# A change to a kernel

A Trainium2 kernel in Tile. Each change is traced through the code before it is run; then its result is given, and at the end why.

## The reference

~~~python
import numpy as np
import jax
import jax.numpy as jnp
def _softmax(x, axis=-1):
    return jax.nn.softmax(x, axis=axis)
def _gelu(x):
    return jax.nn.gelu(x, approximate=True)
def _silu(x):
    return jax.nn.silu(x)
def _sigmoid(x):
    return jax.nn.sigmoid(x)
def _layernorm(x, axis=-1, eps=1e-05):
    m = jnp.mean(x, axis=axis, keepdims=True)
    v = jnp.var(x, axis=axis, keepdims=True)
    return (x - m) / jnp.sqrt(v + eps)
def _scatter_add(tgt, idx, src, axis=0):
    return tgt.at[idx].add(src)
def _segment_sum(src, seg, n):
    return jax.ops.segment_sum(src, seg, n)
kernel_name = 'mk_xattn_ffn_d1_seqx_r4_453614'
def setup_inputs(seed: int=0):
    np.random.seed(seed)
    _w = jnp.asarray
    def _rec_inputs():
        import jax
        import jax.numpy as jnp
        _rk = jax.random.key(seed)
        x = -0.000125 + 0.9999 * jax.random.normal(jax.random.fold_in(_rk, 1), (8, 512, 512), jnp.float32)
        _lenS = 512 - jax.random.randint(jax.random.fold_in(_rk, 7), (8,), 0, max(1, 512 // 4) + 1, jnp.int32)
        _lenS2 = 64 - jax.random.randint(jax.random.fold_in(_rk, 8), (8,), 0, max(1, 64 // 4) + 1, jnp.int32)
        _ctx_2048P = jax.random.normal(jax.random.fold_in(_rk, 11), (8, 16, 512), jnp.float32)
        _ctx_2048c = jax.random.dirichlet(jax.random.fold_in(_rk, 511), 0.3 * jnp.ones((16,), jnp.float32), (8, 64))
        _ctx_2048t = jnp.einsum('bsk,bkd->bsd', _ctx_2048c, _ctx_2048P)
        _ctx_2048t = _ctx_2048t * jax.lax.rsqrt(jnp.mean(jnp.square(_ctx_2048t)) + 1e-12) * 0.953939
        ctx_2048 = -0.000514642 + 1.00011 * (_ctx_2048t + 0.3 * jax.random.normal(jax.random.fold_in(_rk, 611), (8, 64, 512), jnp.float32))
        _validS = jnp.arange(512)[None, :] < _lenS[:, None]
        _validS2 = jnp.arange(64)[None, :] < _lenS2[:, None]
        _causal = jnp.tril(jnp.ones((512, 512), dtype=bool))
        mask_BxS2_bk0 = jnp.logical_not(jnp.broadcast_to(_validS2[:, :], (8, 64)))
        return (x, ctx_2048, mask_BxS2_bk0)
    x, ctx_2048, mask_BxS2_bk0 = _rec_inputs()
    def _L0_xattn_setup():
        import jax, jax.numpy as jnp
        import numpy as np
        key = jax.random.key(seed)
        k1, k2, k3 = jax.random.split(key, 3)
        B, S, D, M = (8, 512, 512, 128)
        hidden_states = jax.random.normal(k1, (B, S, D), dtype=jnp.float32)
        memory_tokens = jax.random.normal(k2, (B, M, D), dtype=jnp.float32)
        memory_mask = jax.random.randint(k3, (B, M), 0, 2).astype(jnp.bool_)
        return {'hidden_states': hidden_states, 'memory_tokens': memory_tokens, 'memory_mask': memory_mask}
    _L0_xattn_all = _L0_xattn_setup()
    _L0_xattn_in = {k: v for k, v in _L0_xattn_all.items() if k in ()}
    del _L0_xattn_all
    def _L0_ffn_setup():
        import jax, jax.numpy as jnp
        import numpy as np
        EPS = 1e-08
        def _rmsnorm(x, g):
            return g * (x * jax.lax.rsqrt(jnp.mean(x * x, axis=-1, keepdims=True) + EPS))
        def _act_quant(x):
            scale = 127.0 / jnp.clip(jnp.max(jnp.abs(x), axis=-1, keepdims=True), 0.0001, None)
            y = jnp.clip(jnp.round(x * scale), -128, 127) / scale
            return x + jax.lax.stop_gradient(y - x)
        def _ternary_quant(w):
            s = jnp.mean(jnp.abs(w))
            wq = jnp.round(jnp.tanh(w / (s + EPS))) * jnp.arctanh(s)
            return w + jax.lax.stop_gradient(wq - w)
        def _linear_bit(x, w, g):
            xq = _act_quant(_rmsnorm(x, g))
            wq = _ternary_quant(w)
            return jnp.einsum('bsd,od->bso', xq, wq)
        key = jax.random.key(seed)
        k = jax.random.split(key, 4)
        B, S, D, H = (4, 512, 512, 2048)
        std_up = float(np.sqrt(2.0 / (D + H)))
        std_dn = float(np.sqrt(2.0 / (H + D)))
        return {'x': jax.random.normal(k[0], (B, S, D), dtype=jnp.float32), 'w1': jax.random.normal(k[1], (H, D), dtype=jnp.float32) * std_up, 'g1': jnp.ones((D,), dtype=jnp.float32), 'w2': jax.random.normal(k[2], (H, D), dtype=jnp.float32) * std_up, 'g2': jnp.ones((D,), dtype=jnp.float32), 'w3': jax.random.normal(k[3], (D, H), dtype=jnp.float32) * std_dn, 'g3': jnp.ones((H,), dtype=jnp.float32)}
    _L0_ffn_all = _L0_ffn_setup()
    _L0_ffn_in = {k: v for k, v in _L0_ffn_all.items() if k in ('w1', 'g1', 'w2', 'g2', 'w3', 'g3')}
    del _L0_ffn_all
    return {'x': x, 'ctx_2048': ctx_2048, 'mask_BxS2_bk0': mask_BxS2_bk0, 'L0_ffn_w1': _L0_ffn_in['w1'], 'L0_ffn_g1': _L0_ffn_in['g1'], 'L0_ffn_w2': _L0_ffn_in['w2'], 'L0_ffn_g2': _L0_ffn_in['g2'], 'L0_ffn_w3': _L0_ffn_in['w3'], 'L0_ffn_g3': _L0_ffn_in['g3']}
def reference(x, ctx_2048, mask_BxS2_bk0, L0_ffn_w1, L0_ffn_g1, L0_ffn_w2, L0_ffn_g2, L0_ffn_w3, L0_ffn_g3):
    import jax
    import jax.numpy as jnp
    def _L0_xattn_ref(hidden_states, memory_tokens, memory_mask):
        import jax, jax.numpy as jnp
        import numpy as np
        B, S, D = hidden_states.shape
        scale = 1.0 / jnp.sqrt(jnp.asarray(D, hidden_states.dtype))
        scores = jnp.einsum('bsd,bmd->bsm', hidden_states, memory_tokens) * scale
        neg_inf = jnp.asarray(-1e+30, scores.dtype)
        scores = jnp.where(memory_mask[:, None, :], scores, neg_inf)
        attn = jax.nn.softmax(scores, axis=-1)
        readout = jnp.einsum('bsm,bmd->bsd', attn, memory_tokens)
        valid_b = jnp.any(memory_mask, axis=-1)
        out = jnp.where(valid_b[:, None, None], readout, jnp.zeros_like(readout))
        return out
    def _L0_ffn_ref(x, w1, g1, w2, g2, w3, g3):
        import jax, jax.numpy as jnp
        import numpy as np
        EPS = 1e-08
        def _rmsnorm(x, g):
            return g * (x * jax.lax.rsqrt(jnp.mean(x * x, axis=-1, keepdims=True) + EPS))
        def _act_quant(x):
            scale = 127.0 / jnp.clip(jnp.max(jnp.abs(x), axis=-1, keepdims=True), 0.0001, None)
            y = jnp.clip(jnp.round(x * scale), -128, 127) / scale
            return x + jax.lax.stop_gradient(y - x)
        def _ternary_quant(w):
            s = jnp.mean(jnp.abs(w))
            wq = jnp.round(jnp.tanh(w / (s + EPS))) * jnp.arctanh(s)
            return w + jax.lax.stop_gradient(wq - w)
        def _linear_bit(x, w, g):
            xq = _act_quant(_rmsnorm(x, g))
            wq = _ternary_quant(w)
            return jnp.einsum('bsd,od->bso', xq, wq)
        swish = jax.nn.silu(_linear_bit(x, w1, g1))
        x_v = _linear_bit(x, w2, g2)
        h = swish * x_v
        return _linear_bit(h, w3, g3)
    x = x + _L0_xattn_ref(_layernorm(x, axis=-1), ctx_2048, mask_BxS2_bk0)
    x = x + _L0_ffn_ref(_layernorm(x, axis=-1), L0_ffn_w1, L0_ffn_g1, L0_ffn_w2, L0_ffn_g2, L0_ffn_w3, L0_ffn_g3)
    return x
_drawn_inputs = setup_inputs
def setup_inputs(seed=0):
    import zlib
    import numpy as np
    out = dict(_drawn_inputs(seed))
    spreads = {'L0_ffn_g1': (1.0, 0.2), 'L0_ffn_g2': (1.0, 0.2), 'L0_ffn_g3': (1.0, 0.2)}
    factors = {}
    for name, (base, spread) in spreads.items():
        noise = np.random.default_rng([zlib.crc32(name.encode()), seed]).standard_normal(out[name].shape)
        drawn = base * np.exp(spread * noise) if base else spread * noise
        out[name] = jnp.asarray(drawn.astype(out[name].dtype))
    for name, factor in factors.items():
        out[name] = (out[name] * factor).astype(out[name].dtype)
    return out
~~~

## The kernel

This version passes the check below. Parts that the changes do not touch are left out, as marked.

~~~python
import base64
import zlib
from array import array
from contextlib import ExitStack
import concourse.bass as bass
import concourse.tile as tile
from concourse import mybir
from concourse._compat import with_exitstack
from concourse.masks import make_identity
F32 = mybir.dt.float32
F16 = mybir.dt.float16
I32 = mybir.dt.int32
I16 = mybir.dt.int16
U8 = mybir.dt.uint8
AF = mybir.ActivationFunctionType
ALU = mybir.AluOpType
AX = mybir.AxisListType
P = 128
LN_EPS = 1e-5
EPS = 1e-8
NEG = -1e30
LN2 = 0.6931471805599453
PE, DVE, ACT, POOL, DMA = "PE", "DVE", "ACT", "POOL", "DMA"
class Buffer:
    def __init__(self, plan, pool, tag, shape, dtype, bufs, name, bound):
        self.make = lambda: pool.tile(shape, dtype, tag=tag, name=name, bufs=bufs)
        self.ap, self.name = None, name
        self.tag = tag if bound else None
        if bound:
            plan.slots[tag] = bufs
        self.writes, self.reads = [], []
        self.ops = []
    def __call__(self):
        if self.ap is None:
            self.ap = self.make()
        return self.ap
class Plan:
    SLOT, PATIENCE, IN_FLIGHT = 200, 100, 8
    LANDS, TABLE, COOLS, WARMS = 910, 1283, 1500, 3000
    TURNS = 6
    MOVES = ()
    LOOSE = {"mm"}
    PRICE = {PE: 0, DVE: 4, ACT: 2, POOL: 1, DMA: 0}
    LAGS = {
        PE: {PE: 3, DVE: 200, ACT: 200, POOL: 200, DMA: 150},
        DVE: {PE: 176, DVE: 127, ACT: 160, POOL: 155, DMA: 150},
        ACT: {PE: 180, DVE: 110, ACT: 143, POOL: 130, DMA: 150},
        POOL: {PE: 150, DVE: 74, ACT: 61, POOL: 88, DMA: 100},
        DMA: {PE: 35, DVE: 0, ACT: 0, POOL: 0, DMA: 100},
    }
    def __init__(self):
        self.ops, self.slots, self.buffers = [], {}, []
    def buffer(self, pool, tag, shape, dtype, bufs, name, bound=True):
        b = Buffer(self, pool, tag, shape, dtype, bufs, name, bound)
        self.buffers.append(b)
        return b
    def view(self, make, name):
        b = Buffer(self, None, None, None, None, 1, name, False)
        b.make = make
        self.buffers.append(b)
        return b
    def op(self, engine, cost, run, writes, reads, table=None, other=()):
        me = len(self.ops)
        deps = set()
        pair = lambda x: x if isinstance(x, tuple) else (x, None)
        meets = lambda a, b: a is None or b is None or a == b
        for b, part in map(pair, reads):
            deps.update(o for q, o in b.writes if meets(part, q))
            b.reads.append((part, me))
            b.ops.append(me)
        for b, part in map(pair, writes):
            deps.update(o for q, o in b.writes + b.reads if meets(part, q) and o != me)
            b.writes.append((part, me))
            b.ops.append(me)
        tiles = {id(b): b for b, _ in map(pair, [*writes, *reads])}.values()
        self.ops.append(Op([(engine, cost, run), *other], deps, [b for b in tiles if b.tag], table))
        for d in deps:
            self.ops[d].users.append(me)
        return me
# ... lines 80 to 91 left out
        run = Schedule(self)
        open_ops = {}
        def opens(i):
            open_ops[i] = [run.ready(i, way) for way in range(len(ops[i].ways))]
# ... lines 96 to 123 left out
        for _ in ops:
# ... lines 125 to 143 left out
    def replay(self, sequence, ways):
        run = Schedule(self)
        for i in sequence:
            if not run.add(i, ways[i]):
                return None
        return run
    def backward(self, run):
        ops = self.ops
        heirs = {id(run.before[id(b)]): b for b in self.buffers if run.before.get(id(b))}
        top = max(run.ends)
        late = [0] * len(ops)
        busy = {e: [] for e in (PE, DVE, ACT, POOL, DMA, None)}
        def latest(engine, at, cost):
            k = 0
            for k, (begin, end) in enumerate([*busy[engine], (-1e9, -1e9)]):
                if begin >= at:
                    continue
                if end <= at - cost:
                    break
                at = min(at, begin)
            busy[engine].insert(k, (at - cost, at))
            return at - cost
# ... lines 166 to 181 left out
        run = self.forward(weight, bias)
# ... lines 183 to 194 left out
    def order(self):
        run = self.known() or self.new()
        self.plan = run.ways, run.starts, run.ends, run
        return sorted(range(len(self.ops)), key=lambda o: (run.starts[o], o)), run.ways
    def known(self):
        codes = array("H", zlib.decompress(base64.b85decode("".join(ORDER.split()))))
        if len(codes) != len(self.ops):
            return None
        ways = [0] * len(codes)
        for c in codes:
            ways[c >> 2] = c & 3
        return self.replay([c >> 2 for c in codes], ways)
# ... lines 207 to 210 left out
        for turn in range(self.TURNS):
# ... lines 212 to 214 left out
        run, weight = best
# ... lines 216 to 220 left out
        def rnd(n):
            nonlocal seed
            seed = (seed * 1103515245 + 12345) & 0x7FFFFFFF
            return (seed >> 8) % n
# ... lines 225 to 242 left out
class Schedule:
    def __init__(self, plan):
        self.plan = plan
        n = len(plan.ops)
        self.ways, self.begins, self.starts, self.ends = ([None] * n for _ in range(4))
        self.free = dict.fromkeys((PE, DVE, ACT, POOL, DMA), 0)
        self.landing, self.wires, self.table, self.cold = [], 0, None, plan.WARMS
        self.slots = {t: [None] * k for t, k in plan.slots.items()}
        self.todo = {id(b): len(set(b.ops)) for b in plan.buffers}
        self.from_, self.until, self.before = {}, {}, {}
    def vacant(self, tag):
        return sorted(
            (self.until[id(b)] if b else 0, k)
            for k, b in enumerate(self.slots[tag]) if b is None or self.todo[id(b)] == 0
        )
    def ready(self, i, way):
        ops, engine = self.plan.ops, self.plan.ops[i].ways[way][0]
        lags = self.plan.LAGS
        return max(
            (self.ends[d] + lags[ops[d].ways[self.ways[d]][0]][engine] for d in ops[i].deps),
            default=0,
        )
    def may_issue(self):
        n = self.plan.IN_FLIGHT
        return self.landing[-n] if len(self.landing) >= n else 0
    def add(self, i, way):
        plan = self.plan
        o = plan.ops[i]
        engine, cost, _ = o.ways[way]
        at = max(self.free[engine], self.ready(i, way))
        for b in o.tiles:
            if id(b) not in self.from_:
                got = self.vacant(b.tag)
                if not got:
                    return False
                until, k = got[0]
                self.before[id(b)] = self.slots[b.tag][k]
                self.slots[b.tag][k] = b
                self.from_[id(b)] = until + plan.SLOT
            at = max(at, self.from_[id(b)])
        if engine == DMA:
            at = max(at, self.may_issue())
        begin = at
        if engine == DMA:
            self.free[DMA] = at + cost[0]
            self.wires = max(self.wires, self.free[DMA] + cost[1]) + cost[2]
            end = self.wires + plan.LANDS
            self.landing.append(end)
        else:
            if engine == ACT and o.table and o.table != self.table:
                at += plan.TABLE if self.table else 0
                self.table = o.table
            if engine == PE:
                if at - self.free[PE] > plan.COOLS:
                    self.cold = at + plan.WARMS
                if at < self.cold:
                    cost = min(2 * cost, cost + self.cold - at)
            end = self.free[engine] = at + cost
        self.ways[i], self.begins[i], self.starts[i], self.ends[i] = way, begin, at, end
        for b in o.tiles:
            self.todo[id(b)] -= 1
            self.until[id(b)] = max(self.until.get(id(b), 0), end)
        return True
class Op:
    def __init__(self, ways, deps, tiles, table):
        self.ways, self.deps, self.tiles, self.table, self.users = ways, deps, tiles, table, []
ORDER = """
c$@<O00001
"""
BIG, HI = 8, 1
TURNED = ((0, 1, 2, 3), ())
Z_TURNED = (0, 1, 2, 3)
AHEAD = 0
# ... lines 316 to 329 left out
):
    nc = tc.nc
    B, S, D = x.shape
    M = mem.shape[1]
    H = w1.shape[0]
    NC = S // P
    ND = D // P
    NH = H // P
    HC = 512
    HW = 1024
    NW = H // HW
    NK = 4
    const = ctx.enter_context(tc.tile_pool(name="const", bufs=1))
    big = ctx.enter_context(tc.tile_pool(name="big", bufs=BIG))
    small = ctx.enter_context(tc.tile_pool(name="small", bufs=6))
    fp = ctx.enter_context(tc.tile_pool(name="fp", bufs=2))
    att = ctx.enter_context(tc.tile_pool(name="att", bufs=2))
    ps_mm = ctx.enter_context(tc.tile_pool(name="ps_mm", bufs=3, space=bass.MemoryType.PSUM))
    ps_o = ctx.enter_context(tc.tile_pool(name="ps_o", bufs=1, space=bass.MemoryType.PSUM))
    ps_a = ctx.enter_context(tc.tile_pool(name="ps_a", bufs=1, space=bass.MemoryType.PSUM))
    V, A, G, T, Q = nc.vector, nc.scalar, nc.gpsimd, nc.tensor, nc.sync
    plan = Plan()
    op = plan.op
    def fixed(name, shape, dtype=F32):
        return plan.buffer(const, name, shape, dtype, 1, name, bound=False)
    def few(name, n, key, dtype=F32, bufs=6):
        return plan.buffer(small, name, [P, n], dtype, bufs, f"{name}_{key}", bound=False)
    def bcast(ap, shape):
        return ap.rearrange("p (n o) -> p n o", o=1).broadcast_to(shape)
    def tiny(run, writes, reads, pool=True):
        op(DVE, 70, lambda: run(V), writes, reads,
           other=[(POOL, 170, lambda: run(G))] if pool else ())
    ident, ident_h = fixed("ident", [P, P]), fixed("ident_h", [P, P], F16)
    mean_w, ones = fixed("mean_w", [P, P]), fixed("ones", [1, P])
    neg_half = fixed("neg_half", [P, NC])
    means = fixed("means", [P, 3])
    alpha = fixed("alpha", [P, 3])
    mask_u8 = fixed("mask_u8", [P, B, M], U8)
# ... lines 368 to 370 left out
    w1T, w2T = (
        fixed(name, [P, NK, HC // P * ND, P], F16) for name in ("w1T", "w2T"))
    w3T = fixed("w3T", [P, NH, D], F16)
    def constants():
        op(POOL, 400, lambda: make_identity(nc, ident()), [ident], [])
        op(POOL, 3400,
           lambda: G.dma_start(
               mask_u8().rearrange("p b m -> p (b m)"),
               mask.rearrange("b m -> (b m)").partition_broadcast(P)),
           [mask_u8], [])
        op(DVE, 150, lambda: V.memset(mean_w(), 1.0 / (H * D)), [mean_w], [])
        op(DVE, 150, lambda: V.memset(ones(), 1.0), [ones], [])
        op(DVE, 20, lambda: V.memset(neg_half(), -0.5), [neg_half], [])
        op(DVE, 140, lambda: V.tensor_copy(ident_h(), ident()), [ident_h], [ident])
    def masks():
        keep = plan.buffer(att, "t", [P, B, M], F32, 2, "keep")
        op(DVE, 335, lambda: V.tensor_copy(keep(), mask_u8()), [keep], [mask_u8])
        op(DVE, 335,
           lambda: V.tensor_scalar(mask_bias(), keep(), -NEG, NEG, ALU.mult, ALU.add),
           [mask_bias], [keep])
        op(DVE, 602, lambda: V.tensor_reduce(valid(), keep(), AX.X, ALU.max), [valid], [keep])
    def rsqrt(dst, src, n, writes, reads):
        op(POOL, 300 + 165 * n,
           lambda: G.tensor_tensor(dst(), src(), neg_half()[:, :n], ALU.pow),
           writes, [*reads, neg_half])
    def flip(dst, src, dst_of, src_of, n, rows, name, on_pe):
        if not on_pe:
            op(DMA, (1244, 6, 900 * n * rows // 1024),
               lambda: Q.dma_start_transpose(dst_of(), src_of()), [dst], src if isinstance(src, list) else [src])
            return
        pt = plan.buffer(ps_mm, "mm", [P, n, rows], F16, 3, f"pt_{name}")
        def turn():
            for i in range(n):
                T.transpose(
                    pt()[:, i, :], src_of()[:, i * P : (i + 1) * P], ident_h()[:rows, :rows]
                )
        op(PE, 107 * n, turn, [pt], [*(src if isinstance(src, list) else [src]), ident_h])
        op(DVE, 62 + n * rows * 11 // 21, lambda: V.tensor_copy(dst_of(), pt()), [dst], [pt],
           other=[(ACT, 60 + n * rows * 5 // 6, lambda: A.copy(dst_of(), pt()))])
    raw = {}
    def load_w(i):
        w = (w1, w2, w3)[i]
        def load(k):
            t = raw[i, k]
            if i < 2:
                rows = w[k * (H // NK) : (k + 1) * (H // NK), :]
                Q.dma_start(
                    t().rearrange("p (j d) -> p j d", d=D), rows.rearrange("(j p) d -> p j d", p=P)
                )
            else:
                Q.dma_start(t(), w[k * P : (k + 1) * P, :])
# ... lines 422 to 430 left out
    def measure_w(i):
        pieces = [(k, 0, H) for k in range(NK - 1)]
        pieces += [(NK - 1, at, H // 2) for at in (0, H // 2)]
        part = few("part", NK + 1, i)
        before = [raw[1, k] for k in range(NK // 2)] if i == 2 else []
        pm = plan.buffer(ps_o, "o", [P, 1], F32, 1, f"pm_{i}")
        for n, (k, at, width) in enumerate(pieces):
            t = lambda k=k, at=at, width=width: raw[i, k]()[:, at : at + width]
            if i < 2:
                junk, place = lambda k=k: w2T()[:, k, :, :].rearrange("p r t -> p (r t)"), (w2T, k)
            else:
                junk = lambda k=k: w3T()[:, NK * k : NK * (k + 1), :].rearrange("p n d -> p (n d)")
                place = (w3T, (k,))
            op(ACT, 150 + width * 5 // 6,
               lambda n=n, t=t, junk=junk, width=width: A.activation(
                   junk()[:, :width], t(), AF.Abs, accum_out=part()[:, n : n + 1]),
               [(part, n), place, *before], [raw[i, k]],
               other=[(DVE, 68 + width * 25 // 24,
                       lambda n=n, t=t: V.tensor_reduce(
                           part()[:, n : n + 1], t(), AX.X, ALU.add,
                           apply_absolute_value=True))])
            op(PE, 100,
               lambda n=n: T.matmul(
                   pm(), mean_w(), part()[:, n : n + 1],
                   start=(n == 0), stop=(n == len(pieces) - 1)),
               [pm], [mean_w, (part, n)])
            if at == 0:
                yield
        ws = few("ws", 1, i)
        op(DVE, 70, lambda: V.tensor_scalar(ws(), pm(), EPS, None, ALU.add), [ws], [pm])
        op(DVE, 75, lambda: V.reciprocal(ws(), ws()), [ws], [])
        op(DVE, 70, lambda: V.tensor_copy(means()[:, i : i + 1], pm()), [(means, i)], [pm])
        stat[i] = ws
        yield
    def quantise_w(i):
        ws = stat[i]
        for k in range(NK):
            t = raw[i, k]
            q = place = plan.buffer(fp, "hT", [P, H], F16, 3, f"tq_{i}_{k}")
            op(ACT, 1893,
               lambda t=t, q=q: A.activation(
                   q().bitcast(I16), t(), AF.Tanh, scale=ws()),
               [place], [t, ws])
            op(DVE, 602, lambda q=q: V.tensor_copy(q(), q().bitcast(I16)), [place], [],
               other=[(POOL, 1950,
                       lambda q=q: G.tensor_scalar(
                           q(), q().bitcast(I16), 1.0, 0.0, ALU.mult, ALU.add))])
            if i < 2 and k not in TURNED[i]:
                wT = (w1T, w2T)[i]
                op(DMA, (2140, 6, 1800),
                   lambda k=k, q=q, wT=wT: Q.dma_start_transpose(wT()[:, k, :, :], q()),
                   [(wT, k)], [place])
            elif i < 2:
                pt = plan.buffer(ps_mm, "mm", [P, H], F16, 3, f"pw_{i}_{k}")
                def turn(q=q, pt=pt):
                    for n in range(0, H, P):
                        T.transpose(pt()[:, n : n + P], q()[:, n : n + P], ident_h())
                op(PE, 900, turn, [pt], [place, ident_h])
                wT = (w1T, w2T)[i]
                to = lambda k=k, wT=wT: wT()[:, k, :, :].rearrange("p r t -> p (r t)")
                op(DVE, 1131, lambda to=to, pt=pt: V.tensor_copy(to(), pt()), [(wT, k)], [pt],
                   other=[(ACT, 1770, lambda to=to, pt=pt: A.copy(to(), pt()))])
            else:
                op(DMA, (2140, 6, 1800),
                   lambda k=k, q=q: Q.dma_start_transpose(w3T()[:, :, k * P : (k + 1) * P], q()),
                   [(w3T, k), *((w3T, (j,)) for j in range(NK)),
                    *(raw[1, j] for j in range(NK // 2))], [place])
            yield
    def arctanh(first, last):
        w = last - first
        f = few("at_f", 24, first, bufs=2)
# ... lines 502 to 506 left out
        given = [(means, k) for k in range(first, last)]
        def v(run, reads=(), pool=True):
            if pool:
                tiny(run, [f, n], list(reads))
            else:
                op(DVE, 75, lambda: run(V), [f, n], list(reads))
# ... lines 513 to 541 left out
        tiny(lambda e: e.tensor_scalar(
                 alpha()[:, first:last], c(SER), 1.0 / 127, 0.0, ALU.mult, ALU.add),
             [(alpha, k) for k in range(first, last)], [f])
    xs, mts, att_state, mem_f = {}, {}, {}, {}
    def load_x(b):
        if b % 2 == 0:
            both = plan.buffer(att, "both", [P, D], F32, 1, f"both_{b}")
            op(DMA, (475, 650, 729),
               lambda: Q.dma_start(both(), mem[b : b + 2].rearrange("b m d -> (b m) d")), [both], [])
            mem_f[b] = mem_f[b + 1] = measure_mem(b, both)
        mt = plan.buffer(att, "mem", [P, D], F32, 2, f"mem_{b}")
        for half in range(2):
            op(DMA, (650, 650, 364),
               lambda half=half: Q.dma_start(mt()[half * M : (half + 1) * M, :], mem[b]),
               [(mt, half)], [])
        xt = plan.buffer(big, "big", [P, NC, D], F32, BIG, f"x_{b}")
        view = x[b].rearrange("(p c) d -> p c d", c=NC)
        n = 2 if b == 0 else NC
        for c in range(0, NC, n):
            op(DMA, (475, 650, 2913 * n // NC),
               lambda c=c: Q.dma_start(xt()[:, c : c + n, :], view[:, c : c + n, :]),
               [(xt, c + i) for i in range(n)], [])
        mts[b], xs[b] = mt, xt
    def measure_mem(b, both):
        f = few("mf", 7, b)
        op(DVE, 602,
           lambda: V.tensor_reduce(
               f()[:, 0:1], both(), AX.X, ALU.max, apply_absolute_value=True), [(f, 0)], [both])
        pr = plan.buffer(ps_a, "a", [1, 2, M], F32, 1, f"pam_{b}")
        op(PE, 110,
           lambda: T.transpose(pr().rearrange("p b m -> p (b m)"), f()[:, 0:1], ident()),
           [pr], [(f, 0), ident])
        tops = few("top", 2, b, bufs=2)
        top = lambda: tops()[0:1, :]
        op(DVE, 198, lambda: V.tensor_reduce(top(), pr(), AX.X, ALU.max), [tops], [pr])
        op(DVE, 70, lambda: V.tensor_scalar(top(), top(), 2e-38, None, ALU.max), [tops], [])
        op(DVE, 70,
           lambda: V.tensor_scalar(
               top().bitcast(I32), top().bitcast(I32), 0x7F800000, None, ALU.bitwise_and),
           [tops], [])
        pe = plan.buffer(ps_a, "a", [P, 2], F32, 1, f"pe_{b}")
        op(PE, 250, lambda: T.matmul(pe(), ones(), top(), start=True, stop=True),
           [pe], [ones, tops])
        op(DVE, 71, lambda: V.reciprocal(f()[:, 1:3], pe()), [(f, 1)], [pe])
        op(DVE, 65,
           lambda: V.tensor_scalar(f()[:, 3:5], pe(), float(D) ** -0.5, None, ALU.mult),
           [(f, 2)], [pe])
        op(DVE, 70,
           lambda: V.tensor_tensor(f()[:, 5:7], pe(), valid()[:, b : b + 2], ALU.mult),
           [(f, 3)], [pe, valid])
        return f
    def split_mem(b):
# ... lines 594 to 605 left out
        return ms, mT, f
    def pre(b, tiles=range(NC)):
        xt = xs[b]
        n, lo, hi = len(tiles), tiles[0], tiles[-1] + 1
# ... lines 610 to 618 left out
        at = lambda k: mv()[:, (2 + k) * n : (3 + k) * n]
# ... lines 620 to 655 left out
            def score(c=c, xT=xT):
                for k in range(2 * ND):
                    T.matmul(
                        psc()[:, c, :, :].rearrange("p s m -> p (s m)"),
                        xT()[:, k, :],
                        mT().rearrange("p (s d) m -> p d s m", s=2)[:, k % ND, :, :],
                        start=(k == 0), stop=(k == 2 * ND - 1),
                    )
# ... lines 664 to 666 left out
        part, cost = lambda: sc()[:, lo:hi, :], 62 + 67 * n
# ... lines 668 to 675 left out
        top = lambda: mx()[:, lo:hi]
# ... lines 677 to 682 left out
    post_state, x_sum = {}, {}
    def expo(*batches, tiles=range(NC)):
        n, lo, hi = len(tiles), tiles[0], tiles[-1] + 1
        if lo == 0:
# ... lines 687 to 693 left out
        def run():
            for b in batches:
                A.activation(post_state[b][0]()[:, lo:hi, :], att_state[b][4]()[:, lo:hi, :], AF.Exp)
        op(ACT, (97 + 53 * n) * len(batches), run, [(post_state[b][0], lo) for b in batches],
           [(att_state[b][4], lo) for b in batches], table="exp")
        yield
    def post(b, tiles=range(NC)):
        ms, _, f, _, _, mx = att_state[b]
        pr, ph, pT = post_state[b]
        xt, xf = xs[b], x_sum[b]
        n, lo, hi = len(tiles), tiles[0], tiles[-1] + 1
        rs, part = lambda: mx()[:, NC + lo : NC + hi], lambda: pr()[:, lo:hi, :]
# ... lines 706 to 721 left out
        for c in range(lo, hi, 2):
            po = plan.buffer(ps_mm, "mm", [P, 2, D], F32, 3, f"po_{b}_{c}")
            def read(c=c, po=po):
                for i in range(2):
                    for s in range(2):
                        T.matmul(
                            po()[:, i, :], pT()[:, c + i, :], ms()[:, s, :],
                            start=(s == 0), stop=(s == 1),
                        )
# ... lines 731 to 744 left out
    def quantise_x(b):
        xt, xf = xs[b], x_sum[b]
        for tiles in ((0,), (1,), (2, 3)) if b == 0 else ((0, 1), (2, 3)):
# ... lines 748 to 751 left out
            RR, AM, QS, FAC = range(4)
# ... lines 753 to 757 left out
            )
            zs = []
            for i, c in enumerate(tiles):
                xm = plan.buffer(fp, "xm", [P, 1, D], F32, 3, f"xm_{b}_{c}")
                minus = lambda c=c: xf()[:, NC + c : NC + c + 1]
                op(POOL, 671,
                   lambda c=c, xm=xm, minus=minus: G.tensor_scalar(
                       xm()[:, 0, :], xt()[:, c, :], 1.0, minus(), ALU.mult, ALU.add),
                   [xm], [(xt, c), (xf, NC + c)],
                   other=[(ACT, 613,
# ... lines 768 to 818 left out
            for i, c in enumerate(tiles):
# ... lines 820 to 835 left out
                zT = plan.buffer(fp, "zT", [P, 2 * ND, P], F16, 5, f"zT_{b}_{c}")
                flip(zT, xm, zT, zq, 2 * ND, P, f"z_{b}_{c}", b == 0 and c in Z_TURNED)
                ready[b, c] = (zT, f, lambda i=i, fac=fac: fac()[:, i, :], late)
                yield
    pending = []
    def start_down():
        b, c, hT, f = pending.pop(0)
        po = plan.buffer(ps_o, "o", [P, D], F32, 1, f"pd_{b}_{c}")
        return b, c, hT, f, po
    def down_quarter(state, q):
        b, c, hT, f, po = state
        def run():
            for n in range(q * NH // 4, (q + 1) * NH // 4):
                T.matmul(
                    po(), hT()[:, n * P : (n + 1) * P], w3T()[:, n, :],
                    start=(n == 0), stop=(n == NH - 1),
                )
        op(PE, 864, run, [po], [(hT, q // 2), w3T])
        if q < 3:
            return
        xt = xs[b]
        op(DVE, 663,
           lambda: V.scalar_tensor_tensor(
               xt()[:, c, :], po(), f()[:, 6:7], xt()[:, c, :], ALU.mult, ALU.add),
           [(xt, c)], [po, (f, 6)])
        view = out[b].rearrange("(p c) d -> p c d", c=NC)
        if b == B - 1:
            op(DMA, (475, 650, 730), lambda: Q.dma_start(view[:, c, :], xt()[:, c, :]), [], [(xt, c)])
        elif c == NC - 1:
            op(DMA, (475, 650, 2913), lambda: Q.dma_start(view, xt()), [], [xt])
    begun = {}
    def linear(b, c, g, j):
        zT = ready[b, c][0]
        ps = plan.buffer(ps_mm, "mm", [P, HW], F32, 3, f"p{g}_{b}_{c}_{j}")
        wT = (w1T, w2T)[g]
        def weight(d, k):
            return wT()[:, k, :, :].rearrange("p (r n) t -> p n r t", n=ND)[:, d, :, :]
        def run():
            for d in range(ND):
                for k in range(HW // HC):
                    T.matmul(
                        ps()[:, k * HC : (k + 1) * HC], zT()[:, g * ND + d, :],
                        weight(d, j * HW // HC + k), start=(d == 0), stop=(d == ND - 1),
                    )
        op(PE, 1730, run, [ps], [zT, (wT, 2 * j), (wT, 2 * j + 1)])
        return ps
    def gate(b, c, j):
        if j == 0:
            begun[b, c] = plan.buffer(big, "big", [P, H], F32, BIG, f"h_{b}_{c}")
        h = begun[b, c]
        _, f, fac, _ = ready[b, c]
        ps = linear(b, c, 0, j)
        op(ACT, 998,
           lambda: A.activation(
               h()[:, j * HW : (j + 1) * HW], ps(), AF.Silu, scale=fac()[:, 0:1]),
           [(h, j)], [ps, (f, (3, 0))], table="silu")
    def up(b, c, between):
        _, factors, fac, late = ready[b, c]
        if late:
            late.pop(0)()
        u = f"{b}_{c}"
        f = few("hf", 7, u, bufs=8)
        col = lambda k: f()[:, k : k + 1]
        ahead = (b, c) in begun
        def combine(j):
            h = begun[b, c]
            cols = lambda: h()[:, j * HW : (j + 1) * HW]
            ps = linear(b, c, 1, j)
            op(DVE, 1196,
               lambda: V.scalar_tensor_tensor(
                   cols(), ps(), fac()[:, 1:2], cols(), ALU.mult, ALU.mult),
               [(h, j)], [ps, (factors, (3, 1))])
            sq = plan.buffer(fp, "sq", [P, HW], F16, 1, f"sq_{u}_{j}")
            op(ACT, 1040,
               lambda: A.activation(
                   sq(), cols(), AF.Square, scale=float(H) ** -0.5, accum_out=col(j)),
               [sq, (f, j)], [(h, j)])
            gain = lambda e: e.tensor_tensor(
                cols(), cols(), g3_bc()[:, j * HW : (j + 1) * HW], ALU.mult)
            op(POOL, 2303, lambda: gain(G), [(h, j)], [g3_bc],
               other=[(DVE, 1135, lambda: gain(V))])
        for j in range(NW):
            if not ahead:
                gate(b, c, j)
            between(2 * j)
            combine(j)
            between(2 * j + 1)
        h = begun[b, c]
        tiny(lambda e: e.scalar_tensor_tensor(col(3), col(0), EPS, col(1), ALU.add, ALU.add),
             [(f, 3)], [(f, 0), (f, 1)], pool=False)
        rsqrt(lambda: col(3), lambda: col(3), 1, [(f, 3)], [])
        op(DVE, 2202,
           lambda: V.tensor_reduce(col(2), h(), AX.X, ALU.max, apply_absolute_value=True),
           [(f, 2)], [h])
        op(DVE, 129, lambda: V.tensor_scalar(col(4), col(2), col(3), 1e-4, ALU.mult, ALU.max),
           [(f, 4)], [(f, 2), (f, 3)])
        op(DVE, 75, lambda: V.reciprocal(col(5), col(4)), [(f, 5)], [(f, 4)])
        op(DVE, 70,
           lambda: V.scalar_tensor_tensor(col(5), col(5), 127.0, col(3), ALU.mult, ALU.mult),
           [(f, 5)], [(f, 3)])
        op(POOL, 150, lambda: G.tensor_tensor(col(6), col(4), alpha()[:, 2:3], ALU.mult),
           [(f, 6)], [(f, 4), (alpha, 2)])
        ints = plan.buffer(fp, "hi", [P, H], I16, HI, f"hi_{u}")
        hq = lambda: ints().bitcast(F16)
        op(ACT, 1893, lambda: A.activation(ints(), h(), AF.Copy, scale=col(5)),
           [ints], [h, (f, 5)],
           other=[(DVE, 1135, lambda: V.tensor_scalar(ints(), h(), col(5), None, ALU.mult))])
        op(DVE, 602, lambda: V.tensor_copy(hq(), ints()), [ints], [],
           other=[(POOL, 1950,
                   lambda: G.tensor_scalar(hq(), ints(), 1.0, 0.0, ALU.mult, ALU.add))])
        hT = plan.buffer(fp, "hT", [P, H], F16, 3, f"hT_{u}")
        for j in range(2):
            op(DMA, (1244, 6, 900),
               lambda j=j: Q.dma_start_transpose(
                   hT()[:, j * H // 2 : (j + 1) * H // 2].rearrange("p (n t) -> p n t", t=P),
                   hq()[:, j * H // 2 : (j + 1) * H // 2]),
               [(hT, j)], [ints])
        pending.append((b, c, hT, f))
    def whole(*steps):
        for s in steps:
            for _ in s:
                pass
# ... lines 958 to 961 left out
    for g, src in enumerate((g1, g2)):
        op(DMA, (475, 650, 730), lambda g=g, src=src: Q.dma_start(g_bc()[:, g, :], src.partition_broadcast(P)),
           [(g_bc, g)], [])
# ... lines 965 to 980 left out
    def once(f, *a):
        f(*a)
        yield
    STEPS = {"measure_w": NK + 1, "quantise_w": NK, "pre": 8, "expo": 1, "post": 3, "half": 5, "once": 1}
    jobs = []
    def job(first, last, *gens):
        def chain():
            for g in gens:
                yield from g
        jobs.append([first, last, sum(STEPS[g.__name__] for g in gens), chain()])
# ... lines 991 to 1020 left out
    def half(z):
        for _ in range(5):
            yield next(z, None)
    LAG = 3
# ... lines 1025 to 1042 left out
                quarters += 1
            up(b, c, between)
    while pending:
        state = start_down()
        for q in range(4):
            down_quarter(state, q)
    order, ways = plan.order()
    if DEBUG:
        DEBUG(plan)
# ... lines 1052 to 1054 left out
DEBUG = None
_INS = [
# ... lines 1057 to 1059 left out
_OUTS = [((8, 512, 512), "float32")]
def kernel(**inputs):
# ... lines 1062 to 1068 left out
    for name in _INS:
        a = _np.ascontiguousarray(inputs[name])
        arrays[f"in_{name}_dram"] = a
        args.append(nc.dram_tensor(f"in_{name}_dram", a.shape, _mybir.dt.from_np(a.dtype), kind="ExternalInput").ap())
    for i, (shape, dtype) in enumerate(_OUTS):
        dt = _mybir.dt.from_np(_np.dtype(dtype))
        args.append(nc.dram_tensor(f"out_{i}_dram", shape, dt, kind="ExternalOutput").ap())
# ... lines 1076 to 1080 left out
~~~

## The check

Each version is built for the chip and then run in the instruction-level simulator with its race detector on. The run must end, and the outputs must be finite and agree with the reference within bounds. A version can fail by a data race, a semaphore race, a deadlock, NaN or inf, wrong values, a read of memory that it has not written, or a refusal by the build. The simulator fills memory that was never written with NaN and refuses most reads of bytes that still belong to an earlier tile. Tile gives a tile its slot at its first write; tiles of one tag take their slots in the order in which the code first writes them, while other ready work may be reordered; a deadlock over slots is found when the kernel is built. The race detector takes semaphore waits and drains, with what follows from them, as order. Queue order serves between TensorE's matmuls and transposes, except in the row-tile case below; on another engine it does not order a compute instruction's write after an earlier compute instruction's read, whatever the distance. It also counts as data races, when nothing orders them, two engines on one PSUM bank and 32-partition quadrant, reads included; two matmuls from different row tiles of one tiling mode into one bank and quadrant; and two Pool instructions in which different Q7 cores both read or both write the same 16 partitions, the cores being counted from each operand's start partition. A wait on an engine's compute instruction covers its earlier compute instructions. Most reads of SBUF or PSUM bytes last written under another tensor's name are refused, padding included.

## Change 1, to the kernel above

~~~diff
--- before.py
+++ after.py
@@ -35,12 +35,13 @@
             self.ap = self.make()
         return self.ap
 class Plan:
-    SLOT, PATIENCE, IN_FLIGHT = 200, 100, 8
-    LANDS, TABLE, COOLS, WARMS = 910, 1283, 1500, 3000
+    START, SLOT, PATIENCE, IN_FLIGHT = 570, 200, 100, 8
+    LANDS, TABLE = 910, 1283
+    TICK, FULL = 3413, 1310
     TURNS = 6
     MOVES = ()
     LOOSE = {"mm"}
-    PRICE = {PE: 0, DVE: 4, ACT: 2, POOL: 1, DMA: 0}
+    PRICE = {PE: 0, DVE: 1, ACT: 1, POOL: 0, DMA: 0}
     LAGS = {
         PE: {PE: 3, DVE: 200, ACT: 200, POOL: 200, DMA: 150},
         DVE: {PE: 176, DVE: 127, ACT: 160, POOL: 155, DMA: 150},
@@ -245,8 +246,9 @@
         self.plan = plan
         n = len(plan.ops)
         self.ways, self.begins, self.starts, self.ends = ([None] * n for _ in range(4))
-        self.free = dict.fromkeys((PE, DVE, ACT, POOL, DMA), 0)
-        self.landing, self.wires, self.table, self.cold = [], 0, None, plan.WARMS
+        self.free = dict.fromkeys((PE, DVE, ACT, POOL, DMA), plan.START)
+        self.landing, self.wires, self.table = [], 0, None
+        self.tick, self.work, self.slow = 0, 0, True
         self.slots = {t: [None] * k for t, k in plan.slots.items()}
         self.todo = {id(b): len(set(b.ops)) for b in plan.buffers}
         self.from_, self.until, self.before = {}, {}, {}
@@ -265,6 +267,21 @@
     def may_issue(self):
         n = self.plan.IN_FLIGHT
         return self.landing[-n] if len(self.landing) >= n else 0
+    def matmuls(self, at, cost):
+        size = self.plan.TICK
+        while True:
+            tick = at // size
+            if tick != self.tick:
+                self.slow = tick != self.tick + 1 or self.work < self.plan.FULL
+                self.tick, self.work = tick, 0
+            rate = 2 if self.slow else 1
+            room = (tick + 1) * size - at
+            if cost * rate <= room:
+                self.work += cost
+                return at + cost * rate
+            self.work += room // rate
+            cost -= room // rate
+            at += room
     def add(self, i, way):
         plan = self.plan
         o = plan.ops[i]
@@ -292,12 +309,7 @@
             if engine == ACT and o.table and o.table != self.table:
                 at += plan.TABLE if self.table else 0
                 self.table = o.table
-            if engine == PE:
-                if at - self.free[PE] > plan.COOLS:
-                    self.cold = at + plan.WARMS
-                if at < self.cold:
-                    cost = min(2 * cost, cost + self.cold - at)
-            end = self.free[engine] = at + cost
+            end = self.free[engine] = self.matmuls(at, cost) if engine == PE else at + cost
         self.ways[i], self.begins[i], self.starts[i], self.ends[i] = way, begin, at, end
         for b in o.tiles:
             self.todo[id(b)] -= 1
@@ -309,7 +321,8 @@
 ORDER = """
 c$@<O00001
 """
-BIG, HI = 8, 1
+BIG, XM, BOTH = 9, 2, 1
+LAST = 2
 TURNED = ((0, 1, 2, 3), ())
 Z_TURNED = (0, 1, 2, 3)
 AHEAD = 0
@@ -404,7 +417,7 @@
                 T.transpose(
                     pt()[:, i, :], src_of()[:, i * P : (i + 1) * P], ident_h()[:rows, :rows]
                 )
-        op(PE, 107 * n, turn, [pt], [*(src if isinstance(src, list) else [src]), ident_h])
+        op(PE, 56 * n * rows // P, turn, [pt], [*(src if isinstance(src, list) else [src]), ident_h])
         op(DVE, 62 + n * rows * 11 // 21, lambda: V.tensor_copy(dst_of(), pt()), [dst], [pt],
            other=[(ACT, 60 + n * rows * 5 // 6, lambda: A.copy(dst_of(), pt()))])
     raw = {}
@@ -433,7 +446,6 @@
         pieces += [(NK - 1, at, H // 2) for at in (0, H // 2)]
         part = few("part", NK + 1, i)
         before = [raw[1, k] for k in range(NK // 2)] if i == 2 else []
-        pm = plan.buffer(ps_o, "o", [P, 1], F32, 1, f"pm_{i}")
         for n, (k, at, width) in enumerate(pieces):
             t = lambda k=k, at=at, width=width: raw[i, k]()[:, at : at + width]
             if i < 2:
@@ -449,17 +461,16 @@
                        lambda n=n, t=t: V.tensor_reduce(
                            part()[:, n : n + 1], t(), AX.X, ALU.add,
                            apply_absolute_value=True))])
-            op(PE, 100,
-               lambda n=n: T.matmul(
-                   pm(), mean_w(), part()[:, n : n + 1],
-                   start=(n == 0), stop=(n == len(pieces) - 1)),
-               [pm], [mean_w, (part, n)])
             if at == 0:
                 yield
+        pm = plan.buffer(ps_o, "o", [P, NK + 1], F32, 1, f"pm_{i}")
+        op(PE, 100, lambda: T.matmul(pm(), mean_w(), part(), start=True, stop=True),
+           [pm], [mean_w, part])
+        mean = lambda: means()[:, i : i + 1]
+        op(DVE, 70, lambda: V.tensor_reduce(mean(), pm(), AX.X, ALU.add), [(means, i)], [pm])
         ws = few("ws", 1, i)
-        op(DVE, 70, lambda: V.tensor_scalar(ws(), pm(), EPS, None, ALU.add), [ws], [pm])
+        tiny(lambda e: e.tensor_scalar(ws(), mean(), EPS, 1.0, ALU.add, ALU.mult), [ws], [(means, i)])
         op(DVE, 75, lambda: V.reciprocal(ws(), ws()), [ws], [])
-        op(DVE, 70, lambda: V.tensor_copy(means()[:, i : i + 1], pm()), [(means, i)], [pm])
         stat[i] = ws
         yield
     def quantise_w(i):
@@ -545,7 +556,7 @@
     xs, mts, att_state, mem_f = {}, {}, {}, {}
     def load_x(b):
         if b % 2 == 0:
-            both = plan.buffer(att, "both", [P, D], F32, 1, f"both_{b}")
+            both = plan.buffer(att, "both", [P, D], F32, BOTH, f"both_{b}")
             op(DMA, (475, 650, 729),
                lambda: Q.dma_start(both(), mem[b : b + 2].rearrange("b m d -> (b m) d")), [both], [])
             mem_f[b] = mem_f[b + 1] = measure_mem(b, both)
@@ -580,7 +591,7 @@
                top().bitcast(I32), top().bitcast(I32), 0x7F800000, None, ALU.bitwise_and),
            [tops], [])
         pe = plan.buffer(ps_a, "a", [P, 2], F32, 1, f"pe_{b}")
-        op(PE, 250, lambda: T.matmul(pe(), ones(), top(), start=True, stop=True),
+        op(PE, 110, lambda: T.matmul(pe(), ones(), top(), start=True, stop=True),
            [pe], [ones, tops])
         op(DVE, 71, lambda: V.reciprocal(f()[:, 1:3], pe()), [(f, 1)], [pe])
         op(DVE, 65,
@@ -758,7 +769,7 @@
             )
             zs = []
             for i, c in enumerate(tiles):
-                xm = plan.buffer(fp, "xm", [P, 1, D], F32, 3, f"xm_{b}_{c}")
+                xm = plan.buffer(fp, "xm", [P, 1, D], F32, XM, f"xm_{b}_{c}")
                 minus = lambda c=c: xf()[:, NC + c : NC + c + 1]
                 op(POOL, 671,
                    lambda c=c, xm=xm, minus=minus: G.tensor_scalar(
@@ -838,9 +849,12 @@
                 ready[b, c] = (zT, f, lambda i=i, fac=fac: fac()[:, i, :], late)
                 yield
     pending = []
-    def start_down():
+    n_short = [0]
+    SHORT = [(B - 1, c) for c in range(NC)][NC - LAST :]
+    def start_down(last=False):
         b, c, hT, f = pending.pop(0)
-        po = plan.buffer(ps_o, "o", [P, D], F32, 1, f"pd_{b}_{c}")
+        pool, tag, bufs = (ps_mm, "mm", 3) if last else (ps_o, "o", 1)
+        po = plan.buffer(pool, tag, [P, D], F32, bufs, f"pd_{b}_{c}")
         return b, c, hT, f, po
     def down_quarter(state, q):
         b, c, hT, f, po = state
@@ -863,6 +877,28 @@
             op(DMA, (475, 650, 730), lambda: Q.dma_start(view[:, c, :], xt()[:, c, :]), [], [(xt, c)])
         elif c == NC - 1:
             op(DMA, (475, 650, 2913), lambda: Q.dma_start(view, xt()), [], [xt])
+    def down_last(state):
+        b, c, hT, f, po = state
+        xt = xs[b]
+        view = out[b].rearrange("(p c) d -> p c d", c=NC)
+        for j in range(2):
+            cols = slice(j * D // 2, (j + 1) * D // 2)
+            def run(q, cols=cols):
+                for n in range(q * NH // 2, (q + 1) * NH // 2):
+                    T.matmul(
+                        po()[:, cols], hT()[:, n * P : (n + 1) * P], w3T()[:, n, cols],
+                        start=(n == 0), stop=(n == NH - 1),
+                    )
+            for q in range(2):
+                op(PE, 874, lambda q=q, run=run: run(q), [(po, j)],
+                   [(hT, q), w3T, *([(po, 0)] if j else [])])
+            op(DVE, 396,
+               lambda cols=cols: V.scalar_tensor_tensor(
+                   xt()[:, c, cols], po()[:, cols], f()[:, 6:7], xt()[:, c, cols],
+                   ALU.mult, ALU.add),
+               [(xt, (c, j))], [(xt, c), (po, j), (f, 6)])
+            op(DMA, (475, 650, 400), lambda cols=cols: Q.dma_start(view[:, c, cols], xt()[:, c, cols]),
+               [], [(xt, (c, j))])
     begun = {}
     def linear(b, c, g, j):
         zT = ready[b, c][0]
@@ -894,9 +930,16 @@
         if late:
             late.pop(0)()
         u = f"{b}_{c}"
-        f = few("hf", 7, u, bufs=8)
+        f = few("hf", 8, u, bufs=8)
         col = lambda k: f()[:, k : k + 1]
         ahead = (b, c) in begun
+        halves = (b, c) in SHORT
+        def largest(j):
+            op(DVE, 1135,
+               lambda: V.tensor_reduce(
+                   col(7 - 5 * j), begun[b, c]()[:, j * HW : (j + 1) * HW], AX.X, ALU.max,
+                   apply_absolute_value=True),
+               [(f, 7 - 5 * j)], [(begun[b, c], j)])
         def combine(j):
             h = begun[b, c]
             cols = lambda: h()[:, j * HW : (j + 1) * HW]
@@ -914,6 +957,8 @@
                 cols(), cols(), g3_bc()[:, j * HW : (j + 1) * HW], ALU.mult)
             op(POOL, 2303, lambda: gain(G), [(h, j)], [g3_bc],
                other=[(DVE, 1135, lambda: gain(V))])
+            if halves:
+                largest(j)
         for j in range(NW):
             if not ahead:
                 gate(b, c, j)
@@ -924,9 +969,13 @@
         tiny(lambda e: e.scalar_tensor_tensor(col(3), col(0), EPS, col(1), ALU.add, ALU.add),
              [(f, 3)], [(f, 0), (f, 1)], pool=False)
         rsqrt(lambda: col(3), lambda: col(3), 1, [(f, 3)], [])
-        op(DVE, 2202,
-           lambda: V.tensor_reduce(col(2), h(), AX.X, ALU.max, apply_absolute_value=True),
-           [(f, 2)], [h])
+        if halves:
+            tiny(lambda e: e.tensor_tensor(col(2), col(2), col(7), ALU.max),
+                 [(f, 2)], [(f, 7)])
+        else:
+            op(DVE, 2202,
+               lambda: V.tensor_reduce(col(2), h(), AX.X, ALU.max, apply_absolute_value=True),
+               [(f, 2)], [h])
         op(DVE, 129, lambda: V.tensor_scalar(col(4), col(2), col(3), 1e-4, ALU.mult, ALU.max),
            [(f, 4)], [(f, 2), (f, 3)])
         op(DVE, 75, lambda: V.reciprocal(col(5), col(4)), [(f, 5)], [(f, 4)])
@@ -935,21 +984,37 @@
            [(f, 5)], [(f, 3)])
         op(POOL, 150, lambda: G.tensor_tensor(col(6), col(4), alpha()[:, 2:3], ALU.mult),
            [(f, 6)], [(f, 4), (alpha, 2)])
-        ints = plan.buffer(fp, "hi", [P, H], I16, HI, f"hi_{u}")
+        hT = plan.buffer(fp, "hT", [P, H], F16, 3, f"hT_{u}")
+        if halves:
+            for j in range(2):
+                place = (w1T, n_short[0] + j)
+                q = lambda k=place[1]: w1T()[:, k, : HW // P, :].rearrange("p r t -> p (r t)")
+                ints = lambda q=q: q().bitcast(I16)
+                from_ = lambda j=j: h()[:, j * HW : (j + 1) * HW]
+                op(ACT, 1003,
+                   lambda ints=ints, from_=from_: A.activation(
+                       ints(), from_(), AF.Copy, scale=col(5)), [place], [(h, j), (f, 5)],
+                   other=[(DVE, 602,
+                           lambda ints=ints, from_=from_: V.tensor_scalar(
+                               ints(), from_(), col(5), 1.0, ALU.mult, ALU.mult))])
+                op(DVE, 335, lambda q=q, ints=ints: V.tensor_copy(q(), ints()), [place], [])
+                flip((hT, j), [place], lambda j=j: hT()[:, j * HW : (j + 1) * HW].rearrange(
+                    "p (n t) -> p n t", t=P), q, HW // P, P, f"h_{u}_{j}", True)
+            n_short[0] += 2
+            pending.append((b, c, hT, f))
+            return
+        ints = lambda: h().bitcast(I16)[:, :H]
         hq = lambda: ints().bitcast(F16)
-        op(ACT, 1893, lambda: A.activation(ints(), h(), AF.Copy, scale=col(5)),
-           [ints], [h, (f, 5)],
-           other=[(DVE, 1135, lambda: V.tensor_scalar(ints(), h(), col(5), None, ALU.mult))])
-        op(DVE, 602, lambda: V.tensor_copy(hq(), ints()), [ints], [],
+        op(ACT, 1893, lambda: A.activation(ints(), h(), AF.Copy, scale=col(5)), [h], [(f, 5)])
+        op(DVE, 602, lambda: V.tensor_copy(hq(), ints()), [h], [],
            other=[(POOL, 1950,
                    lambda: G.tensor_scalar(hq(), ints(), 1.0, 0.0, ALU.mult, ALU.add))])
-        hT = plan.buffer(fp, "hT", [P, H], F16, 3, f"hT_{u}")
         for j in range(2):
             op(DMA, (1244, 6, 900),
                lambda j=j: Q.dma_start_transpose(
                    hT()[:, j * H // 2 : (j + 1) * H // 2].rearrange("p (n t) -> p n t", t=P),
                    hq()[:, j * H // 2 : (j + 1) * H // 2]),
-               [(hT, j)], [ints])
+               [(hT, j)], [h])
         pending.append((b, c, hT, f))
     def whole(*steps):
         for s in steps:
@@ -1043,9 +1108,12 @@
                 quarters += 1
             up(b, c, between)
     while pending:
-        state = start_down()
-        for q in range(4):
-            down_quarter(state, q)
+        state = start_down(True)
+        if pending:
+            for q in range(4):
+                down_quarter(state, q)
+        else:
+            down_last(state)
     order, ways = plan.order()
     if DEBUG:
         DEBUG(plan)
~~~

### Trace

1. The diff in order.
 - `Plan`/`Schedule`: `START`, `TICK`, `FULL`, new `PRICE`, new `matmuls`. `COOLS`, `WARMS` and `self.cold` go.
 - Constants: `BIG` 8 to 9, `XM` 2 (was 3), `BOTH` 1, `LAST` 2. `HI` and the tag `hi` go.
 - `flip` and `pe`: only costs.
 - `measure_w`: five matmuls become one into `pm [P, 5]`, tag `o`; the reduce writes `means`, then `ws`.
 - `start_down(True)` takes its PSUM from tag `mm`; `down_last` works in column halves.
 - `up`: `hf` has 8 columns; `largest(j)`; for `SHORT` tiles the quantised values go into `w1T` and are turned on PE; for other tiles `ints` aliases the front of `h`.
 - Final loop: the last tile uses `down_last`.

2. Cost model. `ORDER` is short, so `known()` presumably returns None unless it holds one code per op, and `new()` searches. `matmuls` loop: for `at` 3400, cost 1730, slow, the tick is 0, room 13, work rises by 6, cost becomes 1724, `at` 3413. Even with room 1, where `room // 2` is 0, `at` advances, so it ends. The model only picks an order that respects `deps` and, for each op, one of its ways; Tile makes the semaphores. `forward`, `backward` and `claim` are partly left out, and whether they name `COOLS` is not visible. The printed uses of it are all removed.

3. `measure_w`. Pieces: k 0, 1, 2 with width 2048, and k 3 twice with 1024, five in all, so columns 0..4 of `part` are all written before the matmul, which names `part` whole. `mean_w` is 128x128 and the output is 5 fp32 columns, 20 bytes in one bank. Summing the five columns equals the old accumulation. `tensor_reduce` reads PSUM on DVE. The `tiny` alternative on Pool reads `means` and writes `ws`, both SBUF, so it is legal. Yields: four with `at == 0` and one at the end, matching `NK + 1`. It closes.

4. Space. `BIG` adds 8192 bytes, `hi` gives back 4096, `XM` gives back 2048, and `hf` goes from 28 to 32 bytes: net about 2 KiB. Several tiles are in left-out lines, so the total cannot be formed. PSUM: `mm` is 3 slots of 4 KiB (6 banks), plus `o` and `a`, 8 in all. A `[P, D]` F32 tile under `mm` is 2 KiB and enlarges nothing.

5. `XM` 2: can the slots lock? A group `(2, 3)` needs two `xm` alive together, and two exist. Each is released after its turn into `zT`. The printed part shows no third one needed.

6. In-place quantise. `h` is `[P, 2048]` F32, its I16 view has 4096 elements, and the first 2048 are written. Element k is read at byte 4k and written at byte 2k, so an ascending stream overwrites only bytes already read. The DVE alternative, where the Trainium skill's VectorE page warns of a two-port mode splitting overlapping operands, is dropped; ScalarE alone runs it. The following copy is 2-byte to 2-byte at equal addresses. The transposes read the same tile by name, and `h` keeps its slot until then. No fault here.

7. `down_last`. Half 0 writes columns 0..255 and half 1 columns 256..511 of one bank. Does `start` of half 1 harm half 0? It clears bits, not data, and half 0's sum is complete, since half 1 lists `(po, 0)` as a read. DVE reading half 0 beside PE writing half 1 would be one bank and quadrant. Both are accesses of one tensor, which Tile serialises by bank. The residual `xt` halves are written and stored under their own parts, and their writers depend on `(xt, c)`. Closed by Tile's bank tracking.

8. `largest`: j=0 writes column 7, j=1 column 2, each after `gain` of its half. The max of both goes to column 2 before `col(4)`. Every column is written before it is read.

9. Short tiles. `SHORT` is `[(7, 2), (7, 3)]`. `n_short` is 0 for the first: the places are `(w1T, 0)` and `(w1T, 1)`, and `q` covers `w1T()[:, k, :8, :]`, 1024 F16 values, half of block k. The second uses blocks 2 and 3. `flip` receives `(hT, j)` and `[place]`, makes a `[P, 8, 128]` F16 PSUM tile of 2 KiB, and turns 8 blocks. Shapes agree.

10. Is `w1T` dead when block 0 is overwritten? Its reader is `linear(b, c, 0, j)`, called from `gate`: `[zT, (wT, 2 * j), (wT, 2 * j + 1)]`. For tile (7,2), both gates are recorded before its quantise, so they are ordered ahead. For tile (7,3), `up` does `if not ahead: gate(b, c, j)`, with `ahead = (b, c) in begun`. `begun` is filled only by `gate` at j 0. If no earlier call made gate (7,3), it is recorded after `up(7, 2)` has finished recording, including the writes of blocks 0 and 1.

11. Following that order: the plan takes hazards in record order, so `linear(7, 3, 0, 0)` depends on the writes of `(w1T, 0)` and `(w1T, 1)` and must come after them. It is a properly ordered read of replaced bytes. `weight(d, k)` reads `rearrange("p (r n) t -> p n r t", n=4)[:, d]`, r 0..3, so indices d, 4+d, 8+d, 12+d; indices 0..7 hold activation integers up to 127 instead of ternary weights. Half of each of blocks 0 and 1, that is 512 of the 2048 hidden units, gets a wrong gate.

12. Could a left-out line call the gate early? `between` and `during` are partly left out. The printed constant is `AHEAD = 0`, and no hunk adds an early gate for (7,3). Printed lines thus give no gate of tile 3 ahead of `up(7, 2)`. Earlier tiles are unaffected, and w2T is not reused.

13. Size. Output rows with c = 3 of batch 7, 128 rows, carry an FFN term of order one. Replacing a quarter of the gates by values tens of times larger dominates the row's norm and its maximum. The numbers stay finite, since fp32 PSUM sums are below about 10^7 and the row is normalised again. No uninitialised bytes or foreign tile names are involved, and no race, because Tile orders each access.

14. Weighing. The in-place quantise and `down_last` close; space grows little. The fault met on every schedule, unless an unseen line gates early, is `w1T` blocks 0 and 1 being overwritten by tile (7,2) before tile (7,3) reads them. The forecast is wrong values in the last batch.

Verdict before the run: it gives wrong values (chance of passing: 36 in 100).

### Result

The version gave wrong values.

~~~text
output 0 (8, 512, 512): relative error 1.367e-01 (under 2e-2 is asked for); farthest at (7, 167, 358): 0.2640655040740967 for -4.99525260925293
~~~

## Trying a fix

Steps 10 and 11 found it: row 167 is 4*41 + 3, so the farthest element of batch 7 lies in tile `(7, 3)`, whose gate reads the replaced `w1T` blocks. A repair can supply storage no later tile reads; each short tile's own `h` does.

~~~diff
--- before.py
+++ after.py
@@ -850,5 +850,4 @@
                 yield
     pending = []
-    n_short = [0]
     SHORT = [(B - 1, c) for c in range(NC)][NC - LAST :]
     def start_down(last=False):
@@ -988,18 +987,14 @@
         if halves:
             for j in range(2):
-                place = (w1T, n_short[0] + j)
-                q = lambda k=place[1]: w1T()[:, k, : HW // P, :].rearrange("p r t -> p (r t)")
+                place = (h, j)
+                q = lambda j=j: h().bitcast(F16)[:, 2 * j * HW : (2 * j + 1) * HW]
                 ints = lambda q=q: q().bitcast(I16)
                 from_ = lambda j=j: h()[:, j * HW : (j + 1) * HW]
                 op(ACT, 1003,
                    lambda ints=ints, from_=from_: A.activation(
-                       ints(), from_(), AF.Copy, scale=col(5)), [place], [(h, j), (f, 5)],
-                   other=[(DVE, 602,
-                           lambda ints=ints, from_=from_: V.tensor_scalar(
-                               ints(), from_(), col(5), 1.0, ALU.mult, ALU.mult))])
+                       ints(), from_(), AF.Copy, scale=col(5)), [place], [(f, 5)])
                 op(DVE, 335, lambda q=q, ints=ints: V.tensor_copy(q(), ints()), [place], [])
                 flip((hT, j), [place], lambda j=j: hT()[:, j * HW : (j + 1) * HW].rearrange(
                     "p (n t) -> p n t", t=P), q, HW // P, P, f"h_{u}_{j}", True)
-            n_short[0] += 2
             pending.append((b, c, hT, f))
             return
~~~

No short tile writes `w1T` any more. Each half puts 1024 F16 values, 2048 bytes, at the front of its own 4096 bytes of `h`, so the halves stay apart. The in-place risk is that of the ordinary tiles, and ScalarE alone takes that step. No tile is added, but `h` now keeps its slot until the PE turns. A different searched order or a hidden second fault remains possible; a pass is likely. Chance of passing: 85 in 100.

The patched version passed the check.

The pass confirms that moving the scratch out of `w1T` mends the values (the patched version was not run on a chip). It cures the fault and keeps both short tiles. It gives up the DVE way of quantising those halves and holds `h` until the PE turns. That no gate of tile 3 comes early rests on left-out lines, which the two runs bear out.

## Why change 1 failed

The rule, that a weight may be overwritten only after its last reader unless it is written again first, comes from the code. Before the change, the printed lines wrote `w1T` only in `quantise_w`, and the integers of `h` had the tag `hi` to themselves, so no printed line replaced a gate's weights. A chip would compute the same wrong rows, since correctly ordered instructions read replaced bytes (not run).

The trace in hindsight. The forecast was right. Step 10 decided it by placing the gate of (7, 3) after the writes of `up(7, 2)`, and step 11 followed the bytes to the hidden units; both hold. Step 12 rested on partly left-out `between` and `during`; the error in c = 3 and the pass of the patched version support its reading. Step 5 also leaned on unseen lines of `quantise_x`, and step 4 could form no space total. The failing version built and ran to a comparison, which settles both the slot doubt and the space doubt for it; the patched version's pass settles them with `h` held longer. The size in step 13, "tens of times larger", was an estimate.

To carry over. When a change reuses a resident tile as scratch, list every reader recorded after the first scratch write, tile by tile. Tracked dependencies order such a read, but they do not bring the old bytes back.
